# A change to a kernel

A Trainium2 kernel in Tile for eight cores. Each change is traced through the code before it is run; then its result is given, and at the end why.

## The inputs

From the reference program:

~~~python
kernel_name = 'mk_prb_d1_jaxref_r4_87a0d9'
~~~

The reference program's inputs, by name, type and shape, before any split over the cores:

~~~text
L0_attn_x: bfloat16 [2, 2048, 256]
L0_attn_Wq: bfloat16 [256, 256]
L0_attn_bq: bfloat16 [256]
L0_attn_Wk: bfloat16 [256, 256]
L0_attn_bk: bfloat16 [256]
L0_attn_Wv: bfloat16 [256, 256]
L0_attn_bv: bfloat16 [256]
L0_attn_Wo: bfloat16 [256, 256]
L0_attn_bo: bfloat16 [256]
L0_attn_relative_k: bfloat16 [511, 16]
L0_attn_relative_v: bfloat16 [511, 16]
L0_ffn_router_w: bfloat16 [8, 256]
L0_ffn_gate_w: bfloat16 [8, 256, 512]
L0_ffn_gate_b: bfloat16 [8, 512]
L0_ffn_up_w: bfloat16 [8, 256, 512]
L0_ffn_up_b: bfloat16 [8, 512]
L0_ffn_down_w: bfloat16 [8, 512, 256]
L0_ffn_down_b: bfloat16 [8, 256]
~~~

## The kernel

This version passes the check below. Parts that the changes do not touch are left out, as marked.

~~~python
import numpy as np
import concourse.bass as bass
from concourse import mybir
BF = mybir.dt.bfloat16
F32 = mybir.dt.float32
I32 = mybir.dt.int32
ALU = mybir.AluOpType
ACT = mybir.ActivationFunctionType
AX = mybir.AxisListType
ENG = mybir.EngineType
NB = 16
NCH = 8
UMIN = -796
TW = 1308
WMIN = -831
A1W = 768
NW1 = 448
NW2 = 708
EXT = 1535
E_PRO = 4
SUM_LO, SUM_HI = 1e-25, 1e25
def input_shard_spec():
    return {"L0_attn_x": ("core_a", None, None)}
def band_kind(c, rb):
    lo, hi = 256 * c, 256 * c + 255
    if rb * 128 - hi > 255:
        return 1
    if rb * 128 + 127 - lo < -766:
        return -1
    return 0
def consts():
    parts = []
    parts.append(np.eye(128))
    bc = np.zeros((128, 128))
# ... lines 35 to 48 stand in the diff
    for q in range(128):
        k, h2 = q % 32, (q // 32) % 2
        for kind in range(3):
# ... lines 52 to 57 stand in the diff
    parts.append(m8)
    parts.append(np.ones((128, 1)))
    return np.concatenate(parts, axis=1).astype(np.float32)
def kernel(tc, ins, outs):
    nc = tc.nc
    out = outs[0]
    x = ins["L0_attn_x"]
    q64 = (nc.sync.partition_id() % 4) * 64
    relk = ins["L0_attn_relative_k"]
    relv = ins["L0_attn_relative_v"]
    CT = nc.inline_tensor(consts(), name="consts_tab")
    per_cm = tc.sbuf_pool(name="per", bufs=1)
    per = per_cm.__enter__()
    work_cm = tc.sbuf_pool(name="work", bufs=2)
    work = work_cm.__enter__()
    dram_cm = tc.tile_pool(name="dram", bufs=1, space=bass.MemoryType.DRAM)
    dram = dram_cm.__enter__()
    w_cm = tc.sbuf_pool(name="wts", bufs=2)
    wpool = w_cm.__enter__()
    pro_cm = tc.sbuf_pool(name="pro", bufs=1)
    pro = pro_cm.__enter__()
    pp_cm = tc.psum_pool(name="pp", bufs=8)
    pp = pp_cm.__enter__()
    xo = per.tile([128, 4, 256], BF, name="xo")
# ... lines 82 to 88 stand in the diff
        wsb[nme] = pro.tile([128, 2, 256], BF, name="w_" + nme)
    xb = pro.tile([128, NB, 256], BF, name="xb")
    def load_w(nme):
        nc.sync.dma_start(out=wsb[nme][:], in_=ins["L0_attn_" + nme].rearrange("(o p) d -> p o d", p=128))
    load_w("Wq")
    nc.sync.dma_start(out=xb[:, 0:4], in_=x[0, 0:512].rearrange("(b p) d -> p b d", p=128))
    load_w("Wk")
    for i in range(1, 4):
        nc.sync.dma_start(out=xb[:, 4 * i:4 * i + 4], in_=x[0, 512 * i:512 * i + 512].rearrange("(b p) d -> p b d", p=128))
    load_w("Wv")
    rel8 = pro.tile([8, 2, 16], BF, name="rel8")
    rel2 = pro.tile([2, 16], BF, name="rel2")
    for a, t in ((0, 0), (1, 510)):
        nc.scalar.dma_start(out=rel8[:, a], in_=relk[t:t + 1].to_broadcast([8, 16]))
        nc.scalar.dma_start(out=rel2[a:a + 1], in_=relk[t:t + 1])
    bqp = pro.tile([8, 2, 16], BF, name="bqp")
# ... lines 105 to 110 stand in the diff
    nc.sync.dma_start(out=gub[:, 0], in_=ins["L0_ffn_gate_b"].rearrange("e (f p) -> (e f) p", p=128))
    nc.sync.dma_start(out=gub[:, 1], in_=ins["L0_ffn_up_b"].rearrange("e (f p) -> (e f) p", p=128))
    rk_sb = pro.tile([128, 4, 16], BF, name="rk_sb")
    nc.sync.dma_start(out=rk_sb[:, 0:3], in_=relk[0:384].rearrange("(t p) k -> p t k", p=128))
    nc.sync.dma_start(out=rk_sb[0:127, 3], in_=relk[384:511])
    bv3 = pro.tile([128, 256], BF, name="bv3")
    nc.sync.dma_start(out=bv3[:], in_=ins["L0_attn_bv"][:].unsqueeze(0).to_broadcast([128, 256]))
    rv2 = pro.tile([128, 2, 16], BF, name="rv2")
    for a, t in ((0, 0), (1, 510)):
        nc.sync.dma_start(out=rv2[:, a], in_=relv[t:t + 1].to_broadcast([128, 16]))
    experts = {}
    def load_expert(e):
        gw = wpool.tile([128, 2, 512], BF, name="gw")
        uw = wpool.tile([128, 2, 512], BF, name="uw")
        dw = wpool.tile([128, 4, 256], BF, name="dw")
        nc.sync.dma_start(out=gw[:], in_=ins["L0_ffn_gate_w"][e].rearrange("(k p) f -> p k f", p=128))
        nc.sync.dma_start(out=uw[:], in_=ins["L0_ffn_up_w"][e].rearrange("(k p) f -> p k f", p=128))
        nc.sync.dma_start(out=dw[:], in_=ins["L0_ffn_down_w"][e].rearrange("(k p) f -> p k f", p=128))
        experts[e] = (gw, uw, dw)
    load_expert(0)
    ext_v = dram.tile([EXT, 16], BF, name="ext_v")
    nc.sync.dma_start(out=ext_v[0:257], in_=relv[0:1].to_broadcast([257, 16]))
    nc.sync.dma_start(out=ext_v[257:768], in_=relv[:, :])
    nc.sync.dma_start(out=ext_v[768:1279], in_=relv[:, :])
    nc.sync.dma_start(out=ext_v[1279:1535], in_=relv[510:511].to_broadcast([256, 16]))
    load_expert(1)
    load_w("Wo")
    dbo = pro.tile([9, 256], BF, name="dbo")
    nc.sync.dma_start(out=dbo[0:8], in_=ins["L0_ffn_down_b"][:, :])
# ... lines 140 to 156 stand in the diff
        mv = pro.tile([128, n, 2], F32, name="mv%d" % n, bufs=3)
        for j in range(n):
            st = pro.tile([128, 6], F32, name="bnst", bufs=4)
            nc.vector.bn_stats(st[:], src[:, j])
            nc.vector.bn_aggr(mv[:, j], st[:])
        ve = pro.tile([128, n], F32, name="ve%d" % n, bufs=3)
        nc.vector.tensor_scalar_add(ve[:], mv[:, :, 1], 1e-5)
        rs = pro.tile([128, n], F32, name="rs%d" % n, bufs=3)
        nc.gpsimd.tensor_tensor(rs[:], ve[:], eps[:].to_broadcast([128, n]), op=ALU.pow)
        nm = pro.tile([128, n], F32, name="nm%d" % n, bufs=3)
        nc.vector.scalar_tensor_tensor(nm[:], mv[:, :, 0], -1.0, rs[:], ALU.mult, ALU.mult)
        return mv, rs, nm
    def psum(shape, dt=F32):
        return pp.tile(shape, dt, name="pp")
    mvo, rso, nmo = ln_stats(xo, 4)
    xn_o = pro.tile([128, 4, 256], BF, name="xn_o")
    for t in range(4):
        nc.vector.tensor_scalar(xn_o[:, t], xo[:, t], mvo[:, t, 0:1], rso[:, t:t + 1], ALU.subtract, ALU.mult)
    xnT = per.tile([128, 2, 512], BF, name="xnT")
    pt = psum([128, 2, 512], BF)
    for kt in range(2):
        for t in range(4):
            nc.tensor.transpose(pt[:, kt, 128 * t:128 * t + 128], xn_o[:, t, 128 * kt:128 * kt + 128], ident)
    nc.scalar.copy(xnT[:], pt[:])
    def wT(nme):
        pt = psum([128, 2, 256], BF)
        for o in range(2):
            for kt in range(2):
                nc.tensor.transpose(pt[:, kt, 128 * o:128 * o + 128], wsb[nme][:, o, 128 * kt:128 * kt + 128], ident)
        return pt
    rp = pro.tile([2, 8, 16], BF, name="rp")
    nc.vector.tensor_copy(rp[:], rel2[:].unsqueeze(1).to_broadcast([2, 8, 16]))
    bqd = pro.tile([8, 2, 2, 32], F32, name="bqd")
    nc.vector.memset(bqd[:], 0.0)
    bqr = pro.tile([8, 2, 2, 16], F32, name="bqr")
    nc.vector.tensor_tensor(bqr[:], bqp[:].unsqueeze(2).to_broadcast([8, 2, 2, 16]), rel8[:].unsqueeze(1).to_broadcast([8, 2, 2, 16]), op=ALU.mult)
    bqs = pro.tile([8, 2, 2], F32, name="bqs")
    nc.vector.reduce_sum(bqs[:], bqr[:], axis=AX.X)
    for a in range(2):
        nc.vector.tensor_copy(bqd[:, a, :, 0:16], bqp[:])
        nc.vector.tensor_copy(bqd[:, a, :, 16:20:2], bqs[:])
# ... lines 198 to 214 stand in the diff
    nc.vector.tensor_copy(rcol[:], ptb[:])
# ... lines 216 to 222 stand in the diff
    wvT = pro.tile([128, 2, 256], BF, name="wvT")
    nc.gpsimd.memset(wkP[:], 0.0)
    nc.gpsimd.memset(wqP[:], 0.0)
    pt = wT("Wq")
    v = pt[:].rearrange("p a (h k) -> p (a h) k", h=16)
    nc.vector.tensor_copy(wqP[:].rearrange("p a h k -> p (a h) k")[:, :, 0:16], v)
    nc.scalar.copy(wqR[:].rearrange("p a h r k -> p (a h) r k"), v.unsqueeze(2).to_broadcast([128, 32, 2, 16]))
    pr = psum([128, 2, 16, 2])
    for kt in range(2):
        for o in range(2):
            nc.tensor.matmul(pr[:, kt, 8 * o:8 * o + 8], wsb["Wq"][:, o, 128 * kt:128 * kt + 128], Rsel[:], start=True, stop=True)
    nc.vector.tensor_copy(wqP[:].rearrange("p a h k -> p (a h) k")[:, :, 16:20:2], pr[:].rearrange("p a h v -> p (a h) v"))
    pt = wT("Wk")
    nc.vector.tensor_copy(wkP[:].rearrange("p a h k -> p (a h) k")[:, :, 0:16], pt[:].rearrange("p a (h k) -> p (a h) k", h=16))
# ... lines 237 to 244 stand in the diff
            for hf in range(2):
                rhs = xnT[:, kt].rearrange("p (c f l) -> p c f l", c=8, f=2)[:, :, hf, :]
# ... lines 247 to 254 stand in the diff
        nc.tensor.transpose(pt[:, 128 * t:128 * t + n], rk_sb[0:n, t], ident[0:n, 0:n])
    extT = pro.tile([16, EXT + 1], BF, name="extT")
    nc.vector.tensor_copy(extT[:, 257:768], pt[:, 0:511])
    nc.vector.tensor_copy(extT[:, 768:1279], pt[:, 0:511])
    nc.vector.tensor_copy(extT[:, 0:257], pt[:, 0:1].to_broadcast([16, 257]))
    nc.vector.tensor_copy(extT[:, 1279:1536], pt[:, 510:511].to_broadcast([16, 257]))
    ext_k = dram.tile([16, EXT + 1], BF, name="ext_k")
    nc.sync.dma_start(out=ext_k[:], in_=extT[:])
    T = per.tile([128, TW], BF, name="T")
    for hf in range(2):
        for i in range(4):
            r0 = 64 * hf + 16 * i
            nc.sync.dma_start(out=T[r0:r0 + 16, :], in_=ext_k[:, bass.ds(227 - 32 * hf - i - q64, TW)])
    Kb = per.tile([128, 4, 2048], BF, name="Kb")
    Km = per.tile([128, 4, 2048], BF, name="Km")
    Vb = per.tile([128, NB, 288], BF, name="Vb")
    Vl = per.tile([128, 8, 288], BF, name="Vl")
    Vh = per.tile([128, 12, 288], BF, name="Vh")
    for vt in (Vb, Vh, Vl):
        nc.gpsimd.memset(vt[:, :, 16:272:17], 1.0)
        nc.gpsimd.memset(vt[:, :, 272:288], 1.0)
    bvl = bv3[:].rearrange("p (h k) -> p h k", h=16)
    rvb = [rv2[:, a].unsqueeze(1).to_broadcast([128, 16, 16]) for a in range(2)]
    def vview(vt, k):
        return vt[:, k, 0:272].rearrange("p (h k) -> p h k", h=16)[:, :, 0:16]
    for g4 in range(4):
        mv, rs, nm = ln_stats(xb[:, 4 * g4:4 * g4 + 4], 4)
        xn = pro.tile([128, 4, 256], BF, name="xn", bufs=2)
        for j in range(4):
            if j < 3:
                nc.scalar.activation(xn[:, j], xb[:, 4 * g4 + j], ACT.Identity, bias=nm[:, j:j + 1], scale=rs[:, j:j + 1])
            else:
                nc.gpsimd.tensor_scalar(xn[:, j], xb[:, 4 * g4 + j], mv[:, j, 0:1], rs[:, j:j + 1], ALU.subtract, ALU.mult)
        xbT = pro.tile([128, 2, 512], BF, name="xbT", bufs=2)
        pt = psum([128, 2, 512], BF)
        for kt in range(2):
            for j in range(4):
                nc.tensor.transpose(pt[:, kt, 128 * j:128 * j + 128], xn[:, j, 128 * kt:128 * kt + 128], ident)
        nc.vector.tensor_copy(xbT[:], pt[:])
        cs = slice(512 * g4, 512 * g4 + 512)
        for tt in range(4):
            pk = psum([128, 512])
            for kt in range(2):
                nc.tensor.matmul(pk[:], wkP[:, kt, 4 * tt:4 * tt + 4, :].rearrange("p h k -> p (h k)"), xbT[:, kt], start=kt == 0, stop=kt == 1)
            nc.scalar.activation(Kb[:, tt, cs], pk[:], ACT.Identity, bias=kbias[:, tt:tt + 1], scale=0.25)
        nc.sync.dma_start(out=Km[64:128, :, cs], in_=Kb[0:64, :, cs])
        nc.sync.dma_start(out=Km[0:64, :, cs], in_=Kb[64:128, :, cs])
        for j in range(4):
            rb = 4 * g4 + j
            pv = psum([128, 256])
            for kt in range(2):
                nc.tensor.matmul(pv[:], xbT[:, kt, 128 * j:128 * j + 128], wvT[:, kt], start=kt == 0, stop=kt == 1)
            nc.vector.tensor_tensor(vview(Vb, rb), pv[:].rearrange("p (h k) -> p h k", h=16), bvl, op=ALU.add)
            if rb >= 4:
                nc.gpsimd.tensor_tensor(vview(Vh, rb - 4), vview(Vb, rb), rvb[1], op=ALU.add)
    Qb = per.tile([128, 8, 8, 16, 4], BF, name="Qb")
    for h in range(16):
        pq = psum([128, 8, 8, 2])
        for kt in range(2):
            for hf in range(2):
                for j in range(2):
                    rhs = xnT[:, kt].rearrange("p (c f g j i) -> p c f g j i", c=8, f=2, g=8, j=2)[:, :, hf, :, j, :]
                    r0 = 64 * hf + 32 * j
                    nc.tensor.matmul(pq[r0:r0 + 32], wqR[:, kt, h].rearrange("p r k -> p (r k)"), rhs, start=kt == 0, stop=kt == 1)
        for j in range(2):
            nc.vector.scalar_tensor_tensor(
                Qb[:, :, :, h, 2 * j:2 * j + 2].rearrange("p c g i -> p (c g) i"), pq[:].rearrange("p c g i -> p (c g) i"), bias[:, 16 + h:17 + h],
                mq[:, 2 * j:2 * j + 2].unsqueeze(1).to_broadcast([128, 64, 2]), ALU.add, ALU.mult)
    pt = psum([128, 64], BF)
    for a in range(2):
        nc.tensor.transpose(pt[:, 32 * a:32 * a + 32], gub[:, a], ident[0:32, 0:32])
    gu = per.tile([128, 64], F32, name="gu")
    nc.vector.tensor_copy(gu[:], pt[:])
    gbh = per.tile([128, 32], F32, name="gbh")
    nc.vector.tensor_scalar_mul(gbh[:], gu[:, 0:32], 0.5)
    xnf = pro.tile([128, 4, 256], F32, name="xnf")
    for t in range(4):
        nc.gpsimd.tensor_scalar(xnf[:, t], xo[:, t], mvo[:, t, 0:1], rso[:, t:t + 1], ALU.subtract, ALU.mult)
    xnTf = pro.tile([128, 2, 512], F32, name="xnTf")
    for kt in range(2):
        pt = psum([128, 512])
        for t in range(4):
            nc.tensor.transpose(pt[:, 128 * t:128 * t + 128], xnf[:, t, 128 * kt:128 * kt + 128], identf)
        nc.scalar.copy(xnTf[:, kt], pt[:])
# ... lines 339 to 341 left out
    pt = psum([128, 2, 8])
    for kt in range(2):
        nc.tensor.transpose(pt[:, kt], rwf[:, 128 * kt:128 * kt + 128], identf[0:8, 0:8])
    nc.vector.tensor_copy(rwT[:], pt[:])
    pw = per.tile([128, 4, 8], F32, name="pw")
    lg = pro.tile([128, 4, 8], F32, name="lg")
    pt = psum([128, 4, 8])
    for t in range(4):
        for kt in range(2):
            nc.tensor.matmul(pt[:, t], xnTf[:, kt, 128 * t:128 * t + 128], rwT[:, kt], start=kt == 0, stop=kt == 1)
# ... lines 352 to 356 left out
    nc.vector.tensor_tensor(ex[:], lg[:], top[:, :, 0:1].to_broadcast([128, 4, 8]), op=ALU.subtract)
    nc.scalar.activation(ex[:], ex[:], ACT.Exp)
    mk = pro.tile([128, 4, 8], F32, name="mk")
    nc.vector.tensor_tensor(mk[:], lg[:], top[:, :, 1:2].to_broadcast([128, 4, 8]), op=ALU.is_ge)
    z = pro.tile([128, 4, 2], F32, name="z")
    nc.vector.reduce_sum(z[:, :, 0:1], ex[:], axis=AX.X)
    nc.vector.tensor_tensor(ex[:], ex[:], mk[:], op=ALU.mult)
    nc.vector.reduce_sum(z[:, :, 1:2], ex[:], axis=AX.X)
    den = pro.tile([128, 4, 1], F32, name="den")
    nc.vector.scalar_tensor_tensor(den[:], z[:, :, 0:1], 1e-9, z[:, :, 1:2], ALU.mult, ALU.add)
    nc.vector.reciprocal(den[:], den[:])
    pf = pro.tile([128, 4, 9], F32, name="pf")
    nc.vector.memset(pf[:], 1.0)
    nc.vector.tensor_tensor(pf[:, :, 0:8], ex[:], den[:].to_broadcast([128, 4, 8]), op=ALU.mult)
    nc.vector.tensor_scalar_mul(pw[:], pf[:, :, 0:8], 0.5)
    dbf = pro.tile([9, 256], F32, name="dbf")
    nc.vector.tensor_copy(dbf[:], dbo[:])
    y = per.tile([128, 4, 256], F32, name="y")
    pfT = pro.tile([9, 4, 128], F32, name="pfT")
    pt = psum([9, 4, 128])
    for t in range(4):
        nc.tensor.transpose(pt[:, t], pf[:, t], identf)
    nc.vector.tensor_copy(pfT[:], pt[:])
    for t in range(4):
        pt = psum([128, 256])
        nc.tensor.matmul(pt[:], pfT[:, t], dbf[:], start=True, stop=True)
        nc.vector.tensor_tensor(y[:, t], pt[:], xo[:, t], op=ALU.add)
    woc = pro.tile([128, 2, 16, 32], BF, name="woc")
    nc.gpsimd.memset(woc[:], 0.0)
    nc.gpsimd.tensor_copy(woc[:].rearrange("p o h k -> p (o h) k")[:, :, 0:16], wsb["Wo"][:].rearrange("p o (h k) -> p (o h) k", h=16))
    woP = per.tile([128, 4, 256], BF, name="woP")
    pt = psum([128, 4, 256], BF)
    for hb in range(4):
        for o in range(2):
# ... lines 391 to 429 stand in the diff
    evf = ext_v[:].rearrange("a k -> (a k)")
    def load_A(dst, w0, n):
        base = evf[bass.ds((192 + w0 - q64) * 16, n * 16)]
        src = bass.AP(base.tensor, base.offset, [[16, 128], [1, n * 16]], runtime_checks=base.runtime_checks, dep_tracking_offset=base.dep_tracking_offset)
        nc.sync.dma_start(out=dst, in_=src)
    A1 = per.tile([128, NW1 * 16], BF, name="A1")
    load_A(A1[:], A1W, NW1)
    pp_cm.__exit__(None, None, None)
    pro_cm.__exit__(None, None, None)
    late_cm = tc.sbuf_pool(name="late", bufs=1, reuse_waits="tile")
# ... lines 440 to 459 stand in the diff
            for hf in range(2):
                K = Kb if p % 2 == hf else Km
# ... lines 462 to 468 stand in the diff
                u = 128 * rb - 256 * c - 4 * g - UMIN
                for hf in range(2):
                    nc.tensor.matmul(
                        s[:, hf, :, 4 * g:4 * g + 4], T[64 * hf:64 * hf + 64, u:u + 128],
# ... lines 473 to 545 stand in the diff
        pc = misc([1, 1])
        nc.tensor.matmul(pc[:], ok[:, 1:2], onesf, start=True, stop=True)
        cnt = work.tile([1, 1], I32, name="cnt")
# ... lines 549 to 601 stand in the diff
            nc.vector.tensor_tensor(yo[:, t], y[:, t], yat[:, t], op=ALU.add)
        every = late.tile([128, 8, n * 256], BF, name="every%d" % n)
        with tc.collective(replica_groups=[list(range(8))], shared_outs=[every[:]], sems=1) as cc:
            (recv,) = cc.sems
            cc.remote_dma_broadcast_einops(every[:], yo[:, ts[0]:ts[0] + n].rearrange("p t d -> p (t d)"), remote_sem=recv, repeat="R p f -> S p R f")
            cc.wait_inc(recv, 16, acquire=[every[:]])
        ov = out[:, :, :].rearrange("b (t c q r) d -> b t c r q d", t=4, c=2, q=4)
        k = 0
        for i, t in enumerate(ts):
            for ch in range(2):
                for b in range(2):
# ... lines 613 to 648 stand in the diff
        cm.__exit__(None, None, None)
~~~

## The check

Each version is built for the chip and then run in the instruction-level simulator with its race detector on. The run must end, and the outputs must be finite and agree with the reference within bounds. A version can fail by a data race, a semaphore race, a deadlock, NaN or inf, wrong values, a read of memory that it has not written, or a refusal by the build. The simulator fills memory that was never written with NaN and refuses most reads of bytes that still belong to an earlier tile. Tile gives a tile its slot at its first write; tiles of one tag take their slots in the order in which the code first writes them, while other ready work may be reordered; a deadlock over slots is found when the kernel is built.

## Change 1, to the kernel above

~~~diff
--- before.py
+++ after.py
@@ -35,14 +35,14 @@
     for m in range(128):
         bc[32 * (m // 32) + 16, m] = 1.0
     parts.append(bc)
-    s = np.zeros((128, 4, 32))
+    s = np.zeros((128, 2, 32))
     for q in range(128):
-        s[q, q // 32, q % 16] = 1.0
-    parts.append(s.reshape(128, 128))
-    mr = np.zeros((128, 2))
+        s[q, q // 64, q % 16] = 1.0
+    parts.append(s.reshape(128, 64))
+    mr = np.zeros((128, 4))
     mq = np.zeros((128, 4))
     for q in range(128):
-        mr[q, 1 - (q % 32) // 16] = 1.0
+        mr[q, 3 - (q % 64) // 16] = 1.0
         mq[q, (q % 64) // 16] = 1.0
     parts += [mr, mq]
     mk = np.zeros((128, 3, 2))
@@ -52,6 +52,12 @@
             if k < 16 or (kind == 0 and k == 16) or (kind == 2 and k == 18):
                 mk[q, kind, h2] = 1.0
     parts.append(mk.reshape(128, 6))
+    m32 = np.zeros((128, 2))
+    for q in range(128):
+        for a in range(2):
+            if q % 32 < 16 or q % 32 == 16 + 2 * a:
+                m32[q, a] = 1.0
+    parts.append(m32)
     m8 = np.zeros((128, 8))
     for q in range(128):
         m8[q, q // 16] = 1.0
@@ -82,7 +88,7 @@
     for ch in range(2):
         src = x[0].rearrange("(t c r) d -> c r t d", t=4, c=2, r=256)[ch]
         nc.sync.dma_start(out=xo[64 * ch:64 * ch + 64], in_=src[bass.ds(q64, 64)])
-    cf = per.tile([128, 405], F32, name="cf")
+    cf = per.tile([128, 345], F32, name="cf")
     nc.scalar.dma_start(out=cf[:], in_=CT[:, :])
     wsb = {}
     for nme in ("Wq", "Wk", "Wv", "Wo"):
@@ -105,6 +111,8 @@
     nc.scalar.dma_start(out=bqp[:], in_=ins["L0_attn_bq"].rearrange("(t h k) -> t h k", t=8, h=2))
     bkk = pro.tile([4, 4, 16], BF, name="bkk")
     nc.scalar.dma_start(out=bkk[:], in_=ins["L0_attn_bk"].rearrange("(t h k) -> t h k", t=4, h=4))
+    bq44 = pro.tile([4, 4, 16], BF, name="bq44")
+    nc.scalar.dma_start(out=bq44[:], in_=ins["L0_attn_bq"].rearrange("(t h k) -> t h k", t=4, h=4))
     bq16 = pro.tile([16, 16], BF, name="bq16")
     nc.scalar.dma_start(out=bq16[:], in_=ins["L0_attn_bq"].rearrange("(h k) -> h k", h=16))
     gub = pro.tile([32, 2, 128], BF, name="gub")
@@ -140,17 +148,18 @@
     nc.sync.dma_start(out=dbo[8:9], in_=ins["L0_attn_bo"][:].unsqueeze(0))
     rw = pro.tile([8, 256], BF, name="rw")
     nc.sync.dma_start(out=rw[:], in_=ins["L0_ffn_router_w"][:, :])
-    cb = per.tile([128, 405], BF, name="cb")
+    cb = per.tile([128, 345], BF, name="cb")
     nc.vector.tensor_copy(cb[:], cf[:])
     identf = cf[:, 0:128]
     ident = cb[:, 0:128]
     bcb = cb[:, 128:256]
-    ssel = cb[:, 256:384].rearrange("p (j m) -> p j m", j=4)
-    mr = cb[:, 384:386]
-    mq = cb[:, 386:390]
-    mkf = cf[:, 390:396].rearrange("p (k h) -> p k h", k=3)
-    m8 = cf[:, 396:404]
-    onesf = cf[:, 404:405]
+    ssel = cb[:, 256:320].rearrange("p (j m) -> p j m", j=2)
+    mr = cb[:, 320:324]
+    mq = cb[:, 324:328]
+    mkf = cf[:, 328:334].rearrange("p (k h) -> p k h", k=3)
+    m32 = cf[:, 334:336]
+    m8 = cf[:, 336:344]
+    onesf = cf[:, 344:345]
     eps = per.tile([128, 1], F32, name="eps")
     nc.vector.memset(eps[:], -0.5)
     def ln_stats(src, n):
@@ -198,17 +207,25 @@
     bkd = pro.tile([4, 4, 32], F32, name="bkd")
     nc.vector.memset(bkd[:], 4.0)
     nc.vector.tensor_copy(bkd[:, :, 0:16], bkk[:])
+    bqf = pro.tile([4, 4, 32], F32, name="bqf")
+    nc.vector.memset(bqf[:], 0.0)
+    nc.vector.tensor_copy(bqf[:, :, 0:16], bq44[:])
+    bqr4 = pro.tile([4, 4, 2, 16], F32, name="bqr4")
+    nc.vector.tensor_tensor(bqr4[:], bq44[:].unsqueeze(2).to_broadcast([4, 4, 2, 16]), rel8[0:4].unsqueeze(1).to_broadcast([4, 4, 2, 16]), op=ALU.mult)
+    bqs4 = pro.tile([4, 4, 2], F32, name="bqs4")
+    nc.vector.reduce_sum(bqs4[:], bqr4[:], axis=AX.X)
+    nc.vector.tensor_copy(bqf[:, :, 16:20:2], bqs4[:])
     bq4 = pro.tile([16, 8, 16], F32, name="bq4")
     nc.vector.tensor_copy(bq4[:], bq16[:].unsqueeze(1).to_broadcast([16, 8, 16]))
     ptf = psum([128, 32])
     nc.tensor.transpose(ptf[:, 0:8], bqd[:].rearrange("t a h k -> t (a h k)"), identf[0:8, 0:8])
     nc.tensor.transpose(ptf[:, 8:12], bkd[:].rearrange("t h k -> t (h k)"), identf[0:4, 0:4])
+    nc.tensor.transpose(ptf[:, 12:16], bqf[:].rearrange("t h k -> t (h k)"), identf[0:4, 0:4])
     nc.tensor.transpose(ptf[:, 16:32], bq4[:].rearrange("h r k -> h (r k)"), identf[0:16, 0:16])
     ptb = psum([128, 2], BF)
     nc.tensor.transpose(ptb[:], rp[:].rearrange("t h k -> t (h k)"), ident[0:2, 0:2])
     bias = per.tile([128, 32], F32, name="bias")
-    nc.vector.tensor_copy(bias[:, 0:12], ptf[:, 0:12])
-    nc.vector.tensor_copy(bias[:, 16:32], ptf[:, 16:32])
+    nc.vector.tensor_copy(bias[:], ptf[:])
     kbias = per.tile([128, 4], F32, name="kbias")
     nc.vector.tensor_scalar_mul(kbias[:], bias[:, 8:12], 0.25)
     rcol = pro.tile([128, 2], F32, name="rcol")
@@ -216,7 +233,7 @@
     Rsel = pro.tile([128, 8, 2], BF, name="Rsel")
     nc.vector.tensor_tensor(Rsel[:], m8.unsqueeze(2).to_broadcast([128, 8, 2]), rcol[:].unsqueeze(1).to_broadcast([128, 8, 2]), op=ALU.mult)
     bm = pro.tile([128, 6, 8], F32, name="bm")
-    nc.vector.tensor_tensor(bm[:], bias[:, 0:8].unsqueeze(1).to_broadcast([128, 6, 8]), cf[:, 390:396].unsqueeze(2).to_broadcast([128, 6, 8]), op=ALU.mult)
+    nc.vector.tensor_tensor(bm[:], bias[:, 0:8].unsqueeze(1).to_broadcast([128, 6, 8]), cf[:, 328:334].unsqueeze(2).to_broadcast([128, 6, 8]), op=ALU.mult)
     wqP = pro.tile([128, 2, 16, 32], BF, name="wqP")
     wkP = pro.tile([128, 2, 16, 32], BF, name="wkP")
     wqR = pro.tile([128, 2, 16, 2, 16], BF, name="wqR")
@@ -237,8 +254,8 @@
     pt = wT("Wv")
     nc.scalar.copy(wvT[:], pt[:])
     Qk = per.tile([128, 8, 8, 2, 32], BF, name="Qk")
-    Ql = per.tile([128, 8, 4, 2, 32], BF, name="Ql")
-    Qh = per.tile([128, 8, 6, 2, 32], BF, name="Qh")
+    Qm = per.tile([128, 8, 8, 2, 32], BF, name="Qm")
+    Qf = per.tile([128, 2, 4, 512], BF, name="Qf")
     for p in range(8):
         pq = psum([128, 8, 32])
         for kt in range(2):
@@ -247,8 +264,14 @@
                 nc.tensor.matmul(pq[64 * hf:64 * hf + 64], wqP[:, kt, 2 * p:2 * p + 2].rearrange("p h k -> p (h k)"), rhs, start=kt == 0, stop=kt == 1)
         for h2 in range(2):
             nc.vector.tensor_scalar(Qk[:, p, :, h2, :], pq[:], bias[:, p:p + 1], mkf[:, 1, h2:h2 + 1], ALU.add, ALU.mult)
-            nc.scalar.activation(Qh[:, p, :, h2, :], pq[:, 0:6], ACT.Identity, bias=bm[:, 4 + h2, p:p + 1], scale=mkf[:, 2, h2:h2 + 1])
-            nc.scalar.activation(Ql[:, p, :, h2, :], pq[:, 4:8], ACT.Identity, bias=bm[:, h2, p:p + 1], scale=mkf[:, 0, h2:h2 + 1])
+            nc.scalar.activation(Qm[:, p, 0:8:2, h2, :], pq[:, 0:8:2], ACT.Identity, bias=bm[:, 4 + h2, p:p + 1], scale=mkf[:, 2, h2:h2 + 1])
+            nc.scalar.activation(Qm[:, p, 1:8:2, h2, :], pq[:, 1:8:2], ACT.Identity, bias=bm[:, h2, p:p + 1], scale=mkf[:, 0, h2:h2 + 1])
+    for hb in range(4):
+        pq = psum([128, 512])
+        for kt in range(2):
+            nc.tensor.matmul(pq[:], wqP[:, kt, 4 * hb:4 * hb + 4].rearrange("p h k -> p (h k)"), xnT[:, kt], start=kt == 0, stop=kt == 1)
+        for a in range(2):
+            nc.vector.tensor_scalar(Qf[:, a, hb], pq[:], bias[:, 12 + hb:13 + hb], m32[:, a:a + 1], ALU.add, ALU.mult)
     pt = psum([16, 512], BF)
     for t in range(4):
         n = 128 if t < 3 else 127
@@ -391,39 +414,39 @@
             nc.tensor.transpose(pt[:, hb, 128 * o:128 * o + 128], woc[:, o, 4 * hb:4 * hb + 4, :].rearrange("p h k -> p (h k)"), ident)
     nc.vector.tensor_copy(woP[:], pt[:])
     hts = {}
-    def ffn_up(e, f, pm):
+    def ffn_up(e, f, pm, t0, n):
         gw, uw, _ = experts[e]
-        if f == 0:
+        if f == 0 and t0 == 0:
             hts[e] = work.tile([128, 4, 512], BF, name="hT", bufs=1)
         hT = hts[e]
-        pg = pm([128, 512])
-        for kt in range(2):
-            nc.tensor.matmul(pg[:], gw[:, kt, 128 * f:128 * f + 128], xnT[:, kt], start=kt == 0, stop=kt == 1)
-        pu = pm([128, 512])
-        for kt in range(2):
-            nc.tensor.matmul(pu[:], uw[:, kt, 128 * f:128 * f + 128], xnT[:, kt], start=kt == 0, stop=kt == 1)
+        pgu = [pm([128, 512]), pm([128, 512])] if n == 512 else [pm([128, 2, 256])] * 2
+        pg, pu = (pgu[0][:], pgu[1][:]) if n == 512 else (pgu[0][:, 0], pgu[0][:, 1])
+        for w, po in ((gw, pg), (uw, pu)):
+            for kt in range(2):
+                nc.tensor.matmul(po, w[:, kt, 128 * f:128 * f + 128], xnT[:, kt, t0:t0 + n], start=kt == 0, stop=kt == 1)
+        j = 4 * e + f
         th = work.tile([128, 512], BF, name="th")
-        j = 4 * e + f
-        nc.scalar.activation(th[:], pg[:], ACT.Tanh, bias=gbh[:, j:j + 1], scale=0.5)
-        t1 = work.tile([128, 512], BF, name="t1")
-        nc.gpsimd.tensor_scalar_add(t1[:], th[:], 1.0)
+        nc.scalar.activation(th[:, 0:n], pg, ACT.Tanh, bias=gbh[:, j:j + 1], scale=0.5)
+        ub = work.tile([128, 512], BF, name="ub")
+        nc.vector.tensor_scalar_add(ub[:, 0:n], pu, gu[:, 32 + j:33 + j])
         a1 = work.tile([128, 512], BF, name="a1")
-        nc.vector.scalar_tensor_tensor(a1[:], pg[:], gu[:, j:j + 1], t1[:], ALU.add, ALU.mult)
-        nc.vector.scalar_tensor_tensor(hT[:, f], pu[:], gu[:, 32 + j:33 + j], a1[:], ALU.add, ALU.mult)
+        nc.vector.scalar_tensor_tensor(a1[:, 0:n], pg, gu[:, j:j + 1], ub[:, 0:n], ALU.add, ALU.mult)
+        nc.vector.scalar_tensor_tensor(hT[:, f, t0:t0 + n], th[:, 0:n], 1.0, a1[:, 0:n], ALU.add, ALU.mult)
     def ffn_down(e, tp, pm):
         dw = experts[e][2]
         hT = hts[e]
-        for t in (2 * tp, 2 * tp + 1):
-            pd = pm([128, 256])
+        pd = pm([128, 2, 256])
+        for i in range(2):
+            t = 2 * tp + i
             for f in range(4):
-                nc.tensor.matmul(pd[:], hT[:, f, 128 * t:128 * t + 128], dw[:, f], start=f == 0, stop=f == 3)
-            nc.vector.scalar_tensor_tensor(y[:, t], pd[:], pw[:, t, e:e + 1], y[:, t], ALU.mult, ALU.add)
-    def ffn_quanta(e, pm):
-        return [lambda f=f: ffn_up(e, f, pm) for f in range(4)] + [lambda tp=tp: ffn_down(e, tp, pm) for tp in range(2)]
+                nc.tensor.matmul(pd[:, i], hT[:, f, 128 * t:128 * t + 128], dw[:, f], start=f == 0, stop=f == 3)
+            nc.vector.scalar_tensor_tensor(y[:, t], pd[:, i], pw[:, t, e:e + 1], y[:, t], ALU.mult, ALU.add)
+    def ffn_quanta(e, pm, n):
+        return [lambda f=f, t0=t0: ffn_up(e, f, pm, t0, n) for t0 in range(0, 512, n) for f in range(4)] + [lambda tp=tp: ffn_down(e, tp, pm) for tp in range(2)]
     for e in range(E_PRO):
         if e >= 2:
             load_expert(e)
-        for qn in ffn_quanta(e, psum):
+        for qn in ffn_quanta(e, psum, 512):
             qn()
     for rb in range(8):
         nc.gpsimd.tensor_tensor(vview(Vl, rb), vview(Vb, rb), rvb[0], op=ALU.add)
@@ -440,20 +463,24 @@
     late = late_cm.__enter__()
     ps_s_cm = tc.psum_pool(name="ps_s", bufs=2)
     ps_s = ps_s_cm.__enter__()
-    ps_v_cm = tc.psum_pool(name="ps_v", bufs=2)
+    ps_v_cm = tc.psum_pool(name="ps_v", bufs=1)
     ps_v = ps_v_cm.__enter__()
-    ps_m_cm = tc.psum_pool(name="ps_m", bufs=2)
+    ps_m_cm = tc.psum_pool(name="ps_m", bufs=1)
     ps_m = ps_m_cm.__enter__()
     A2 = late.tile([128, NW2 * 16], BF, name="A2")
     load_A(A2[:], 0, NW2)
     yat = late.tile([128, 4, 256], F32, name="yat")
     yo = late.tile([128, 4, 256], BF, name="yo")
-    rng = late.tile([128, NCH, 2], F32, name="rng")
+    rng = late.tile([128, 4, 2], F32, name="rng")
     def misc(shape, dt=F32):
         return ps_m.tile(shape, dt, name="m")
-    def scores(c, rb):
+    def far(cc, rb):
+        ks = [band_kind(2 * cc + a, rb) for a in range(2)]
+        return ks[0] if ks[0] == ks[1] else 0
+    def scores_band(c, rb):
         kind = band_kind(c, rb)
-        Q, c0 = ((Ql, c - 4), (Qk, c), (Qh, c))[kind + 1]
+        assert kind == 0 or (kind == 1) == (c % 2 == 0)
+        Q = Qm if kind else Qk
         s = ps_s.tile([128, 2, 16, 32], F32, name="s")
         sf = s[:].rearrange("p f h l -> p f (h l)")
         for p in range(8):
@@ -462,7 +489,7 @@
                 nc.tensor.matmul(
                     sf[:, hf, 64 * p:64 * p + 64],
                     K[64 * hf:64 * hf + 64, p // 2, 128 * rb:128 * rb + 128],
-                    Q[64 * hf:64 * hf + 64, p, c0].rearrange("p a b -> p (a b)"),
+                    Q[64 * hf:64 * hf + 64, p, c].rearrange("p a b -> p (a b)"),
                     start=p == 0, stop=p == 7 and kind != 0, skip_group_check=True)
         if kind == 0:
             for g in range(8):
@@ -473,73 +500,147 @@
                         Qb[64 * hf:64 * hf + 64, c, g].rearrange("p h i -> p (h i)"),
                         start=False, stop=g == 7, skip_group_check=True)
         return s
-    def soft(s, name="P", bufs=8):
-        P = late.tile([128, 2, 16, 32], BF, name=name, bufs=bufs)
-        nc.scalar.activation(P[:].rearrange("p f h l -> p (f h l)"), s[:].rearrange("p f h l -> p (f h l)"), ACT.Exp)
+    def scores_far(cc, rb, jp):
+        a = 0 if far(cc, rb) < 0 else 1
+        s = ps_s.tile([128, 2, 4, 128], F32, name="s")
+        for hb in range(4):
+            for j2 in range(2):
+                r0 = 32 * (2 * jp + j2)
+                nc.tensor.matmul(s[:, j2, hb], Kb[r0:r0 + 32, hb, 128 * rb:128 * rb + 128], Qf[r0:r0 + 32, a, hb, 128 * cc:128 * cc + 128],
+                                 start=hb == 0, stop=hb == 3, skip_group_check=True, tile_position=(r0, 0))
+        return s
+    def flat(ap):
+        return ap.rearrange("p a b c -> p (a b c)")
+    def step_scores(cc, rb, use):
+        for i in range(2):
+            use(i, scores_far(cc, rb, i) if far(cc, rb) else scores_band(2 * cc + i, rb))
+    def step_exp(cc, rb, name="P", bufs=4):
+        P = late.tile([128, 2, 1024], BF, name=name, bufs=bufs)
+        step_scores(cc, rb, lambda i, s: nc.scalar.activation(P[:, i], flat(s[:]), ACT.Exp))
         return P
-    def pv_unit(c, rb, P, avr):
-        kind = band_kind(c, rb)
-        V, k0 = ((Vl, rb), (Vb, rb), (Vh, rb - 4))[kind + 1]
+    def alloc_acc():
+        return ps_v.tile([128, 512], F32, name="av"), [ps_v.tile([128, 512], F32, name="ar%d" % i) for i in range(2)]
+    bands = [[rb for rb in range(NB) if band_kind(c, rb) == 0] for c in range(NCH)]
+    def step_pv(cc, rb, P, acc):
+        av, ar = acc
+        f = far(cc, rb)
         for h in range(16):
             ct, hb = h % 4, h // 4
-            nc.tensor.matmul(avr[32 * ct:32 * ct + 32, 64 * hb:64 * hb + 64], V[:, k0, 17 * h:17 * h + 32], P[:, :, h, :],
-                             start=rb == 0 and hb == 0, stop=False, skip_group_check=True)
-        if kind == 0:
-            for m in range(8):
-                for j in range(4):
-                    l0 = 16 * j + 2 * m
-                    w = 128 * rb - 256 * c - l0 - 1 - WMIN
-                    At, w = (A1, w - A1W) if w >= A1W else (A2, w)
-                    nc.tensor.matmul(avr[32 * j:32 * j + 32, 256 + 32 * m:256 + 32 * m + 32], At[:, 16 * w:16 * w + 32],
-                                     P[:, j // 2, :, l0 % 32:l0 % 32 + 2],
-                                     start=False, stop=False, skip_group_check=True)
-    ats = {}
-    def fin1(c, avr):
-        o2 = work.tile([128, 8, 16, 2], BF, name="o2")
-        nc.vector.tensor_tensor(o2[:].rearrange("p m h i -> p (m h) i"), avr[:, 256:512].rearrange("p (a i) -> p a i", i=2), mr.unsqueeze(1).to_broadcast([128, 128, 2]), op=ALU.mult)
-        return o2
-    def fin2(c, avr, o2):
-        for hb in range(4):
+            if f:
+                V, k0 = (Vl, rb) if f < 0 else (Vh, rb - 4)
+                runs = [(V, k0, P[:].rearrange("p i n -> p (i n)")[:, 512 * ct + 128 * hb:512 * ct + 128 * hb + 128], 0, 128)]
+            else:
+                ks = [band_kind(2 * cc + i, rb) for i in range(2)]
+                Pv = P[:].rearrange("p i (f h l) -> p i f h l", f=2, h=16)
+                if ks[0] == ks[1]:
+                    runs = [(Vb, rb, Pv.rearrange("p i f h l -> p (i f) h l")[:, :, h, :], 0, 128)]
+                else:
+                    runs = []
+                    for i in range(2):
+                        V, k0 = ((Vl, rb), (Vb, rb), (Vh, rb - 4))[ks[i] + 1]
+                        runs.append((V, k0, Pv[:, i, :, h, :], 64 * i, 64))
+            for V, k0, rhs, o, n in runs:
+                nc.tensor.matmul(av[32 * ct:32 * ct + 32, 128 * hb + o:128 * hb + o + n], V[:, k0, 17 * h:17 * h + 32], rhs,
+                                 start=rb == 0 and hb == 0 and o == 0, stop=False, skip_group_check=True)
+        for i in range(2):
+            c = 2 * cc + i
+            if band_kind(c, rb) == 0:
+                Pv = P[:, i].rearrange("p (f h l) -> p f h l", f=2, h=16)
+                for g in range(8):
+                    for hf in range(2):
+                        w = 128 * rb - 256 * c - 32 * hf - 4 * g - 3 - WMIN
+                        At, w = (A1, w - A1W) if w >= A1W else (A2, w)
+                        nc.tensor.matmul(ar[i][64 * hf:64 * hf + 64, 64 * g:64 * g + 64], At[:, 16 * w:16 * w + 64], Pv[:, hf, :, 4 * g:4 * g + 4],
+                                         start=rb == bands[c][0] and g == 0, stop=rb == bands[c][-1], skip_group_check=True)
+    def finish_steps(cc, acc):
+        av, ar = acc
+        st = {}
+        o2 = work.tile([128, 2, 8, 16, 4], BF, name="o2", bufs=1)
+        for i in range(2):
+            nc.vector.tensor_tensor(o2[:, i].rearrange("p g h i -> p (g h) i"), ar[i][:].rearrange("p (a i) -> p a i", i=4), mr.unsqueeze(1).to_broadcast([128, 128, 4]), op=ALU.mult)
+        def fin2():
+            for hb in range(4):
+                for hf in range(2):
+                    for ct in range(4):
+                        h = 4 * hb + ct
+                        for i in range(2):
+                            o = 128 * hb + 64 * i + 32 * hf
+                            nc.tensor.matmul(av[32 * ct:32 * ct + 32, o:o + 32], ssel[:, hf], o2[:, i, :, h, :], start=False, stop=True, skip_group_check=True)
+            hi = work.tile([128, 512], BF, name="hi", bufs=1)
+            nc.vector.tensor_copy(hi[:], av[:])
+            lo = work.tile([128, 512], BF, name="lo", bufs=1)
+            nc.vector.tensor_tensor(lo[:], av[:], hi[:], op=ALU.subtract)
+            st["hl"] = hi, lo
+        def fin3():
+            pb = misc([128, 512])
+            nc.tensor.matmul(pb[:], bcb, st["hl"][0][:], start=True, stop=False)
+            nc.tensor.matmul(pb[:], bcb, st["hl"][1][:], start=False, stop=True)
+            rc = work.tile([128, 512], F32, name="rc", bufs=1)
+            nc.vector.reciprocal(rc[:], pb[:])
+            st["at"] = work.tile([128, 4, 128], BF, name="at", bufs=1)
+            nc.vector.tensor_tensor(st["at"][:].rearrange("p b l -> p (b l)"), av[:], rc[:], op=ALU.mult)
+            nc.vector.reduce_max(rng[:, cc, 0:1], rc[:], axis=AX.X)
+            nc.vector.tensor_reduce(rng[:, cc, 1:2], rc[:], axis=AX.X, op=ALU.min)
+        def fin4():
+            py = misc([128, 256])
+            for hb in range(4):
+                nc.tensor.matmul(py[:], st["at"][:, hb], woP[:, hb], start=hb == 0, stop=hb == 3)
+            nc.vector.tensor_copy(yat[:, cc], py[:])
+        return [fin2, fin3, fin4]
+    mrow = dram.tile([NCH, 1024], BF, name="mrow")
+    def redo(cc):
+        mxt = late.tile([128, 2, 1024], BF, name="Pg", bufs=1)
+        mx = mxt[:].rearrange("p i (f h l) -> p i f h l", f=2, h=16)
+        for rb in range(NB):
+            def upd(i, s):
+                if far(cc, rb):
+                    for j2 in range(2):
+                        for k in range(2):
+                            for hf in range(2):
+                                d = mx[:, k, hf, 2 * i + j2:16:4, :]
+                                v = s[:, j2, :, 64 * k + 32 * hf:64 * k + 32 * hf + 32]
+                                if rb == 0:
+                                    nc.vector.tensor_copy(d, v)
+                                else:
+                                    nc.vector.tensor_tensor(d, v, d, op=ALU.max)
+                else:
+                    d, v = flat(mx[:, i]), flat(s[:])
+                    if rb == 0:
+                        nc.vector.tensor_copy(d, v)
+                    else:
+                        nc.vector.tensor_tensor(d, v, d, op=ALU.max)
+            step_scores(cc, rb, upd)
+        for k in range(2):
+            c = 2 * cc + k
+            m8t = work.tile([128, 8], F32, name="m8t", bufs=1)
+            pt = misc([128, 1024], BF)
+            mf = flat(mx[:, k])
+            for b in range(8):
+                nc.tensor.transpose(pt[:, 128 * b:128 * b + 128], mf[:, 128 * b:128 * b + 128], ident)
+            nc.vector.reduce_max(m8t[:], pt[:].rearrange("p (k r) -> p k r", k=8), axis=AX.X)
+            mn = work.tile([128, 8], BF, name="mn", bufs=1)
+            nc.vector.tensor_scalar_mul(mn[:], m8t[:], -1.0)
+            nc.sync.dma_start(out=mrow[c].rearrange("(b p) -> p b", p=128), in_=mn[:])
+            src = mrow[c:c + 1].rearrange("o (f p a l) -> o f p a l", f=2, p=8, a=2)
+            for hf in range(2):
+                for h2 in range(2):
+                    r = 32 * (2 * hf + h2) + 17
+                    for Q in (Qk, Qm):
+                        nc.sync.dma_start(out=Q[r:r + 1, :, c, h2, :], in_=src[:, hf, :, h2, :])
+            srcf = mrow[c:c + 1].rearrange("o (f b j l) -> o f b j l", f=2, b=4, j=4)
             for j in range(4):
-                for ct in range(4):
-                    h = 4 * hb + ct
-                    nc.tensor.matmul(avr[32 * ct:32 * ct + 32, 64 * hb + 16 * j:64 * hb + 16 * j + 16], ssel[:, j], o2[:, :, h, :],
-                                     start=False, stop=True, skip_group_check=True)
-        hi = work.tile([128, 256], BF, name="hi")
-        nc.vector.tensor_copy(hi[:], avr[:, 0:256])
-        lo = work.tile([128, 256], BF, name="lo")
-        nc.vector.tensor_tensor(lo[:], avr[:, 0:256], hi[:], op=ALU.subtract)
-        return hi, lo
-    def fin3(c, avr, hl, tag):
-        pb = misc([128, 256])
-        nc.tensor.matmul(pb[:], bcb, hl[0][:], start=True, stop=False)
-        nc.tensor.matmul(pb[:], bcb, hl[1][:], start=False, stop=True)
-        rc = work.tile([128, 256], F32, name="rc")
-        nc.vector.reciprocal(rc[:], pb[:])
-        if c % 2 == 0:
-            ats[c // 2] = work.tile([128, 4, 2, 64], BF, name="at" + tag)
-        nc.vector.tensor_tensor(ats[c // 2][:, :, c % 2], avr[:, 0:256].rearrange("p (b l) -> p b l", b=4), rc[:].rearrange("p (b l) -> p b l", b=4), op=ALU.mult)
-        nc.vector.reduce_max(rng[:, c, 0:1], rc[:], axis=AX.X)
-        nc.vector.tensor_reduce(rng[:, c, 1:2], rc[:], axis=AX.X, op=ALU.min)
-    def fin4(c):
-        t = c // 2
-        py = misc([128, 256])
-        for hb in range(4):
-            nc.tensor.matmul(py[:], ats[t][:, hb].rearrange("p c l -> p (c l)"), woP[:, hb], start=hb == 0, stop=hb == 3)
-        nc.vector.tensor_copy(yat[:, t], py[:])
-    def finish_steps(c, avr, tag=""):
-        st = {}
-        steps = [lambda: st.update(hl=fin2(c, avr, st["o2"])), lambda: fin3(c, avr, st["hl"], tag)]
-        if c % 2 == 1:
-            steps.append(lambda: fin4(c))
-        st["o2"] = fin1(c, avr)
-        return steps
-    mrow = dram.tile([NCH, 1024], BF, name="mrow")
-    def guard(cs):
-        n = len(cs)
+                for hf in range(2):
+                    for a in range(2):
+                        nc.sync.dma_start(out=Qf[32 * j + 17:32 * j + 18, a, :, 64 * c + 32 * hf:64 * c + 32 * hf + 32], in_=srcf[:, hf, :, j, :])
+        acc = alloc_acc()
+        for rb in range(NB):
+            step_pv(cc, rb, step_exp(cc, rb, "Pg", 1), acc)
+        for stp in finish_steps(cc, acc):
+            stp()
+    def guard(ccs):
         mm = work.tile([128, 2], F32, name="mm")
-        nc.vector.reduce_max(mm[:, 0:1], rng[:, cs[0]:cs[-1] + 1, 0], axis=AX.X)
-        nc.vector.tensor_reduce(mm[:, 1:2], rng[:, cs[0]:cs[-1] + 1, 1], axis=AX.X, op=ALU.min)
+        nc.vector.reduce_max(mm[:, 0:1], rng[:, ccs[0]:ccs[-1] + 1, 0], axis=AX.X)
+        nc.vector.tensor_reduce(mm[:, 1:2], rng[:, ccs[0]:ccs[-1] + 1, 1], axis=AX.X, op=ALU.min)
         ok = work.tile([128, 2], F32, name="ok")
         nc.vector.tensor_scalar(ok[:, 0:1], mm[:, 0:1], 1.0 / SUM_LO, None, ALU.is_le)
         nc.vector.scalar_tensor_tensor(ok[:, 1:2], mm[:, 1:2], 1.0 / SUM_HI, ok[:, 0:1], ALU.is_ge, ALU.mult)
@@ -549,53 +650,8 @@
         nc.vector.tensor_copy(cnt[:], pc[:])
         rv = nc.values_load(cnt[0:1, 0:1], min_val=0, max_val=128)
         with tc.If(rv < 128):
-            for c in cs:
-                mx = late.tile([128, 1024], F32, name="mx")
-                for rb in range(NB):
-                    s = scores(c, rb)
-                    sv = s[:].rearrange("p f h l -> p (f h l)")
-                    if rb == 0:
-                        nc.vector.tensor_copy(mx[:], sv)
-                    else:
-                        nc.vector.tensor_tensor(mx[:], sv, mx[:], op=ALU.max)
-                m8t = work.tile([128, 8], F32, name="m8t")
-                for half in range(2):
-                    pt = misc([128, 512])
-                    for k in range(4):
-                        nc.tensor.transpose(pt[:, 128 * k:128 * k + 128], mx[:, 512 * half + 128 * k:512 * half + 128 * k + 128], identf)
-                    nc.vector.reduce_max(m8t[:, 4 * half:4 * half + 4], pt[:].rearrange("p (k r) -> p k r", k=4), axis=AX.X)
-                mn = work.tile([128, 8], BF, name="mn")
-                nc.vector.tensor_scalar_mul(mn[:], m8t[:], -1.0)
-                nc.sync.dma_start(out=mrow[c].rearrange("(b p) -> p b", p=128), in_=mn[:])
-                for hf in range(2):
-                    for h2 in range(2):
-                        r = 32 * (2 * hf + h2) + 17
-                        src = mrow[c:c + 1].rearrange("o (f p a l) -> o f p a l", f=2, p=8, a=2)[:, hf, :, h2, :]
-                        for kind, (Q, c0) in enumerate(((Ql, c - 4), (Qk, c), (Qh, c))):
-                            if any(band_kind(c, rb) == kind - 1 for rb in range(NB)):
-                                nc.sync.dma_start(out=Q[r:r + 1, :, c0, h2, :], in_=src)
-                avr = ps_v.tile([128, 512], F32, name="avr")
-                for rb in range(NB):
-                    pv_unit(c, rb, soft(scores(c, rb), "Pg", 1), avr)
-                for stp in finish_steps(c, avr, "g"):
-                    stp()
-    units = [(c, rb) for c in range(NCH) for rb in range(NB)]
-    fillers = []
-    for e in range(E_PRO, 8):
-        fillers += [lambda e=e: load_expert(e)] + ffn_quanta(e, misc)
-    todo = []
-    Ps = {}
-    avrs = {}
-    def fill():
-        if todo:
-            todo.pop(0)()
-        if fillers:
-            f = fillers.pop(0)
-            f()
-            if f.__defaults__ and len(f.__defaults__) == 1 and len(fillers) % 7 == 6:
-                fillers.pop(0)()
-    evs = []
-    every_b = [None]
+            for cc in ccs:
+                redo(cc)
     def combine_and_send(ts):
         n = len(ts)
         for t in ts:
@@ -613,36 +669,41 @@
                     eng = (nc.sync, nc.scalar)[k % 2] if n == 1 else nc.sync
                     k += 1
                     eng.dma_start(out=ov[b, t, ch], in_=every[64 * ch:64 * ch + 64, 4 * b:4 * b + 4, 256 * i:256 * i + 256])
-    def S(k):
-        if k < 128:
-            Ps[k] = soft(scores(*units[k]))
+    fillers = []
+    for e in range(E_PRO, 8):
+        qs = ffn_quanta(e, misc, 256)
+        fillers += [lambda e=e, q0=qs[0]: (load_expert(e), q0())] + qs[1:]
+    todo = []
+    pvq = []
+    accs = {}
     man_cm = tc.manual_schedule(engines={ENG.PE, ENG.Activation})
     man_cm.__enter__()
-    S(0)
-    S(1)
-    for g in range(32):
-        S(4 * g + 2)
-        S(4 * g + 3)
-        fill()
-        S(4 * g + 4)
-        S(4 * g + 5)
-        for k in range(4 * g, 4 * g + 4):
-            c, rb = units[k]
+    def drain_pv(keep, most):
+        while len(pvq) > keep and most > 0 and not (todo and len(todo) > 1):
+            cc, rb, P = pvq.pop(0)
             if rb == 0:
-                avrs[c] = ps_v.tile([128, 512], F32, name="avr")
-            pv_unit(c, rb, Ps.pop(k), avrs[c])
-        if g % 4 == 3:
-            todo += finish_steps(g // 4, avrs[g // 4])
-        if g == 27:
+                accs[cc] = alloc_acc()
+            step_pv(cc, rb, P, accs[cc])
+            most -= 1
+            if rb == NB - 1:
+                todo.extend(finish_steps(cc, accs[cc]))
+    for k in range(64):
+        cc, rb = k // NB, k % NB
+        pvq.append((cc, rb, step_exp(cc, rb)))
+        if todo:
+            todo.pop(0)()
+        drain_pv(1, 2)
+        if fillers:
+            fillers.pop(0)()
+        if k == 53:
             while fillers:
                 fillers.pop(0)()
-            while todo:
-                todo.pop(0)()
-            guard([0, 1, 2, 3, 4, 5])
+            guard([0, 1, 2])
             combine_and_send([0, 1, 2])
+    drain_pv(0, 9)
     while todo:
         todo.pop(0)()
-    guard([6, 7])
+    guard([3])
     combine_and_send([3])
     man_cm.__exit__(None, None, None)
     for cm in (ps_m_cm, ps_v_cm, ps_s_cm, late_cm, w_cm, dram_cm, work_cm, per_cm):
~~~

### Trace

1. Hunks in order.
- `consts()`: `s` becomes 2x32, `mr` has 4 columns, `m32` is added; the width is 345.
- `cf`/`cb` slices are renumbered.
- `bq44`, `bqf`, `bqr4`, `bqs4` are added; `ptf` columns 12:16 feed `bias[:, 12:16]`.
- `Ql`/`Qh` become `Qm`, and `Qf` is new.
- `ffn_up` takes `t0, n`, and `ffn_up`/`ffn_down` pack PSUM tiles; `t1` becomes `ub`.
- `ps_v` and `ps_m` go from bufs=2 to 1; `rng` has 4 rows.
- `scores`, `soft`, `pv_unit` become `scores_far`, `scores_band`, `step_exp`, `step_pv` with tags `av`, `ar0`, `ar1`.
- The finish steps work on pairs `cc`; `redo` replaces the guard body.
- The main loop has 64 steps with `todo`, `pvq`, and guards at `k == 53` and at the end.

2. Constants. 128+128+64+4+4+6+2+8+1 = 345. The slices 256:320, 320:324, 324:328, 328:334, 334:336, 336:344, 344:345 follow the append order, and `bm` uses 328:334. This agrees.

3. Is `Qf` built like the old masked Q? `bqf` row t, head h goes to partition 32h+k, column 12+t. `wqP[:, kt, 4*hb:4*hb+4]` gives the same partitions. `m32` keeps k<16 and row 16 (a=0) or 18 (a=1), as the old kinds 0 and 2 did. `Kb[r0:r0+32, hb]` holds head 4hb+j, so the contraction pairs like with like. Row 17 is zero until `redo`. `ptf[:, 12:16]` is transposed into before `bias` copies all 32 columns.

4. Chunk kinds: c is in band for rb 2c-6 to 2c+3. For a pair, rb 4cc+4 and 4cc+5 have the even chunk at kind 1, and rb 4cc-6 and 4cc-5 have the odd chunk at -1. So the assert holds, and `Qm` writes exactly even/high and odd/low.

5. Row tiles in `scores_far`: could two of them write one bank? `s[:, j2, hb]` has a stride of 512 fp32 per j2, one 2 KiB bank. r0=0 and 32 go to different banks; 64 and 96 go to the next tile. The Trainium skill's PSUM page says that different row tiles must not share a bank at once. Here each has its own, and a slot is rewritten only after the Exp, or `upd` in `redo`, has read it. `start=hb==0` clears the bank once, and the later columns overwrite.

6. `step_pv`. Far rhs offset 512*ct = 1024*jp+512*j2, matching P. In quadrant ct the first write has `start` at rb=0, hb=0, o=0; other columns find clear bits. For `ar`, w at its extremes is 0 (rb=2c-6, hf=1, g=7) and 1212; 1212-768+4 = 448 = NW1. The largest A2 value is 700, and 700+4 is below 708. Query 4g+i needs sub-row 3-i, as `mr[q, 3 - (q % 64) // 16]` selects. `ssel[:, hf]` folds 64 rows onto k. The indices close.

7. FFN: `(pg+bg)*(pu+bu)*(tanh+1)` equals the old product. With n=256, `pg` finishes before `pu` starts in the same bank, so the clear of bits loses nothing. ACT and DVE reads of that one tile are serialized by its bank tracking. Each instruction has at most one PSUM tensor input.

8. PSUM banks: s is 2 banks times 2, `av`, `ar0`, `ar1` one each, `m` one: 8. It fits exactly, with no spare accumulator.

9. SBUF in bytes per partition, late phase, rounded to 32: per 116288 (Q tiles 24576, Kb/Km 32768, V 20736, Qb 8192, A1 14336, the rest 15680); work 17664; wts 12288; late 22656+4096+2048+32+16384+4096+12288+4096 = 65696. The sum is 211936, under about 212,800. It is tight and it fits as printed; lines 339-341 and 352-356 are not shown.

10. P slots: does the queue overrun bufs=4? At k=16 the pop of (0,15) puts three steps in `todo`, which stops the drain. At k=17 fin2 runs, leaving two, still blocked. At k=18 three P tiles are queued, fin3 leaves one step, and two are drained. At most three are live, so four slots do.

11. `av` handover between pairs: `not (todo and len(todo) > 1)` keeps (1,0) from writing `av` before fin3 of pair 0, the last reader of `av`, has been issued. fin4 does not use `av`. The regular loop is therefore safe with bufs=1.

12. What is live in `av` at the guard? (2,15) is pushed at k=47 and popped at k=48; fin2 runs at k=49 and fin3 at k=50. In that same k=50, `drain_pv(1, 2)` pops (3,0) and (3,1), where rb==0 calls `alloc_acc()` and `step_pv` writes `av` with start. By k=53 the PVs up to (3,4) have been issued, with (3,5) in the queue. Fillers number 40 and are gone after k=39, so nothing delays this.

13. At k=53 comes `guard([0, 1, 2])`. Its `If` body is built whether or not it is taken at run time. `redo(0)` runs `acc = alloc_acc()` and then `step_pv(0, 0, ...)`, whose first matmul writes a new tile of tag `av`. The pool is `tc.psum_pool(name="ps_v", bufs=1)`, and that tag's one slot belongs to `accs[3]`'s `av`.

14. When is that slot released? After every accessor of `accs[3]`'s `av`, among them PVs (3,5) to (3,15), fin2's matmuls and reads and fin3's reads. All of these are traced after the `If`. PE is under `tc.manual_schedule`, so its later matmuls cannot move ahead, and the `If` is one unit in any case. The matmul in `redo` waits for a release that needs PE work behind it. This is a cycle.

15. Do `ar0` and `ar1` make the same cycle? Chunk 6 first enters its band at rb=6 and chunk 7 at rb=8, so at k=53 neither has been written for pair 3. Those slots are free. Only `av` closes the cycle, and one tag is enough. The old code had `ps_v` bufs=2, which left a second slot for the guard's `avr`.

16. Other parts of `redo`: `mxt` and the later P share tag `Pg` with bufs=1; `mxt`'s last reads, the transposes, precede the first `step_exp`. The final `guard([3])` finds `av` free. Neither adds a fault.

17. Weighing: the index changes, banks and space close. The slot cycle on `av` at the first guard holds on every schedule and does not depend on data, since slots are allocated when the kernel is built. The forecast is a deadlock over the `av` slot, found at build before any value is computed.

Verdict before the run: it deadlocks (chance of passing: 4 in 100).

### Result

The version deadlocked.

~~~text
concourse.bass_interp.DeadlockException: Deadlock detected!
Tile av_7025 (needed by I-6231, BassTileConditionalBlock from kernel.py::652) is waiting for a slot of tag 'av' (without tag= or offset=, a tile's tag is its name) of pool 'ps_v' (bufs=1); all of that tag's slots are held by av_6055.
If the tiles on a line above must be live at the same time, raise bufs= for their tag or give some of them another tag.
Core 0, ins I-13074, InstTensorTensor from kernel.py::658 deadlocked waiting for instruction I-8153, InstTensorCopy from kernel.py::588 to complete in instruction I-13074
Core 0, ins I-13075, InstTensorTensor from kernel.py::658 deadlocked waiting for instruction I-10531, InstTensorCopy from kernel.py::588 to complete in instruction I-13075
Core 0, ins I-13081, InstRemoteDMABroadcastHostgenTriggerAnt from kernel.py::662 deadlocked waiting for instruction I-13075, InstTensorTensor from kernel.py::658 to complete in instruction I-13081
Core 0, ins I-13081, InstRemoteDMABroadcastHostgenTriggerAnt from kernel.py::662 deadlocked waiting for instruction I-13074, InstTensorTensor from kernel.py::658 to complete in instruction I-13081
Core 0, ins I-13082, InstRemoteWaitInc from kernel.py::663 deadlocked waiting for instruction I-13081, InstRemoteDMABroadcastHostgenTriggerAnt from kernel.py::662 to complete in instruction I-13082
Core 0, ins I-13083, InstDMACopy from kernel.py::671 deadlocked waiting for instruction I-13082, InstRemoteWaitInc from kernel.py::663 to complete in instruction I-13083
Core 0, ins I-13084, InstDMACopy from kernel.py::671 deadlocked waiting for instruction I-13082, InstRemoteWaitInc from kernels/kernel
~~~

## Trying a fix

Steps 12 to 14 found this: `av_7025`, needed by the conditional `I-6231`, is the `av` of `redo`, and `av_6055` is pair 3's, holding the only slot of tag `av`. The guard must run at `k == 50`, before `drain_pv`, after flushing fin4; a second slot would exceed eight banks.

~~~diff
--- before.py
+++ after.py
@@ -693,12 +693,14 @@
         if todo:
             todo.pop(0)()
+        if k == 50:
+            while fillers:
+                fillers.pop(0)()
+            while todo:
+                todo.pop(0)()
+            guard([0, 1, 2])
+            combine_and_send([0, 1, 2])
         drain_pv(1, 2)
         if fillers:
             fillers.pop(0)()
-        if k == 53:
-            while fillers:
-                fillers.pop(0)()
-            guard([0, 1, 2])
-            combine_and_send([0, 1, 2])
     drain_pv(0, 9)
     while todo:
~~~

At k=50 fin3 of pair 2 has been issued and the flush issues fin4, so `rng` and `yat` are complete and `av` has no later reader. Pair 3 then has only three queued P tiles within bufs=4, and `redo` uses tag `Pg`. Its accumulators are first written after the conditional. Space is unchanged. The remaining risk is a race or a value fault in the new score paths that the deadlock hid. Chance of passing: 82 in 100.

The patched version passed the check.

The run confirms that with the guard before `drain_pv` at k=50 the build completes and the check's races and values hold; the patched version was not run on a chip. It cures the fault for the check and keeps all of the change, but PVs (3,0) to (3,4) and score steps 51 to 53 no longer precede the block. "must run at `k == 50`" is too strong: holding pair 3's drain through k=51 would also leave `av` closed, with four `P` tiles queued.

## Why change 1 failed

The check's text says that a tile takes its slot at its first write; that the slot is freed only after the tile's last access is Tile's rule. A conditional block is scheduled as one unit, and `tc.manual_schedule` keeps the PE's order, so pair 3's matmuls traced after the block cannot run ahead of it to free the slot that it needs. The earlier kernel emptied `todo`, chunk 6's finish included, before its guard at `g == 27`, so no accumulator was open.

On a chip. The build stops while the instructions are being ordered, so no program exists and nothing reaches a chip.

The trace in hindsight. The forecast was right. Steps 12 to 14 decided it.

Step 15 misstates the old protection: "left a second slot for the guard's `avr`". At `g == 27` units 108 to 111 complete chunk 6 and `todo` is emptied, so both slots were free. Step 15's finding that `av` alone blocks fits the message. Recounted, 211936 bytes, eight banks and 40 fillers hold. Step 9 flagged its left-out lines. The patched version's pass settles, for this check, the space and the indices on the path that the run took; the printed result does not say whether the arm with `redo` was executed.

To carry over. When a change cuts the slots of a pool, list which tiles of each tag are open at every conditional block, including the arm expected not to run. A tile of that pool whose first write is in the arm needs a slot that is free or can be freed without work held behind the block; with one slot and a fixed order, the earlier tile's last access must come before the block.
